# A change to a kernel

A Trainium2 kernel in raw Bass for eight cores. Each change is traced through the code before it is run; then its result is given, and at the end why.

## The inputs

From the reference program:

~~~python
kernel_name = 'mk_prb_d1_jaxref_1024_ab427d'
def setup_inputs(seed: int = 0):
    np.random.seed(seed)
    _w = jnp.asarray
    def _L0_attn_setup():
        import jax, jax.numpy as jnp
        import numpy as np
        import math
        D_MODEL = 1024
        EMB = 1024
        key = jax.random.key(seed)
        ks = jax.random.split(key, 9)
        s = 1.0 / math.sqrt(EMB)
        x = jax.random.normal(ks[0], (4, 2048, EMB), dtype=jnp.float32)
        W1 = jax.random.uniform(ks[1], (EMB, EMB), minval=-s, maxval=s)
        b1 = jax.random.uniform(ks[2], (EMB,), minval=-s, maxval=s)
        W2 = jax.random.uniform(ks[3], (EMB, EMB), minval=-s, maxval=s)
        b2 = jax.random.uniform(ks[4], (EMB,), minval=-s, maxval=s)
        W3 = jax.random.uniform(ks[5], (EMB, EMB), minval=-s, maxval=s)
        b3 = jax.random.uniform(ks[6], (EMB,), minval=-s, maxval=s)
        W4 = jax.random.uniform(ks[7], (EMB, EMB), minval=-s, maxval=s)
        b4 = jax.random.uniform(ks[8], (EMB,), minval=-s, maxval=s)
        return {'x': x, 'W1': W1, 'b1': b1, 'W2': W2, 'b2': b2, 'W3': W3, 'b3': b3, 'W4': W4, 'b4': b4}
    _L0_attn_in = _L0_attn_setup()
    def _L0_ffn_setup():
        import jax, jax.numpy as jnp
        import numpy as np
        OUT_FEATURES = 512
        IN_FEATURES = 512
        def _unfold_tt(G1, G2):
            W = jnp.einsum('abcd,cefg->abefdg', G1, G2)
            return W.reshape(OUT_FEATURES, IN_FEATURES)
        key = jax.random.key(seed)
        ks = jax.random.split(key, 5)
        std = np.sqrt(2.0 / IN_FEATURES).astype(np.float32)
        x = jax.random.normal(ks[0], (8, 4096, 2 * IN_FEATURES), dtype=jnp.float32)
        G1_R = jax.random.uniform(ks[1], (1, 32, 4, 32), jnp.float32, -std, std)
        G2_R = jax.random.uniform(ks[2], (4, 16, 1, 16), jnp.float32, -std, std)
        G1_I = jax.random.uniform(ks[3], (1, 32, 4, 32), jnp.float32, -std, std)
        G2_I = jax.random.uniform(ks[4], (4, 16, 1, 16), jnp.float32, -std, std)
        bias_real = jnp.zeros((OUT_FEATURES,), jnp.float32)
        bias_imag = jnp.zeros((OUT_FEATURES,), jnp.float32)
        return {'x': x, 'G1_R': G1_R, 'G2_R': G2_R, 'G1_I': G1_I, 'G2_I': G2_I, 'bias_real': bias_real, 'bias_imag': bias_imag}
    _L0_ffn_in = _L0_ffn_setup()
    _d = {
        "L0_attn_x": _L0_attn_in["x"],
        "L0_attn_W1": _L0_attn_in["W1"],
        "L0_attn_b1": _L0_attn_in["b1"],
        "L0_attn_W2": _L0_attn_in["W2"],
        "L0_attn_b2": _L0_attn_in["b2"],
        "L0_attn_W3": _L0_attn_in["W3"],
        "L0_attn_b3": _L0_attn_in["b3"],
        "L0_attn_W4": _L0_attn_in["W4"],
        "L0_attn_b4": _L0_attn_in["b4"],
        "L0_ffn_G1_R": _L0_ffn_in["G1_R"],
        "L0_ffn_G2_R": _L0_ffn_in["G2_R"],
        "L0_ffn_G1_I": _L0_ffn_in["G1_I"],
        "L0_ffn_G2_I": _L0_ffn_in["G2_I"],
        "L0_ffn_bias_real": _L0_ffn_in["bias_real"],
        "L0_ffn_bias_imag": _L0_ffn_in["bias_imag"],
    }
    _x0 = _d["L0_attn_x"]
    _d["L0_attn_x"] = jax.random.normal(jax.random.fold_in(jax.random.key(seed), 1), (8, 4096, 1024), dtype=_x0.dtype)
    del _x0
    return _d
~~~

## The kernel

This version passes the check below.

~~~python
import numpy as np
import concourse.bass as bass
import concourse.mybir as mybir
from concourse.bass_utils import run_bass_kernel_spmd
from contextlib import ExitStack
F32 = mybir.dt.float32
BF16 = mybir.dt.bfloat16
AF = mybir.ActivationFunctionType
ALU = mybir.AluOpType
AX = mybir.AxisListType
D = 1024
NCORES = 8
SCALE = 0.03125
T = 4096
NT = T // 128
NTB = T // 512
NGRP = NT // 4
AFOLD = 13
NPE = 8
def build_nc():
    nc = bass.Bass("TRN2", target_bir_lowering=False,
                   dynamic_dma_scratch_size=8192)
    x_d = nc.dram_tensor("x", [T, D], F32, kind="ExternalInput").ap()
    w1_d = nc.dram_tensor("W1", [D, D], F32, kind="ExternalInput").ap()
    b1_d = nc.dram_tensor("b1", [D], F32, kind="ExternalInput").ap()
    w2_d = nc.dram_tensor("W2", [D, D], F32, kind="ExternalInput").ap()
    b2_d = nc.dram_tensor("b2", [D], F32, kind="ExternalInput").ap()
    w3_d = nc.dram_tensor("W3", [D, D], F32, kind="ExternalInput").ap()
    b3_d = nc.dram_tensor("b3", [D], F32, kind="ExternalInput").ap()
    w4_d = nc.dram_tensor("W4", [D, D], F32, kind="ExternalInput").ap()
    b4_d = nc.dram_tensor("b4", [D], F32, kind="ExternalInput").ap()
    g1r_d = nc.dram_tensor("G1R", [1, 32, 4, 32], F32, kind="ExternalInput").ap()
    g2r_d = nc.dram_tensor("G2R", [4, 16, 1, 16], F32, kind="ExternalInput").ap()
    g1i_d = nc.dram_tensor("G1I", [1, 32, 4, 32], F32, kind="ExternalInput").ap()
    g2i_d = nc.dram_tensor("G2I", [4, 16, 1, 16], F32, kind="ExternalInput").ap()
    br_d = nc.dram_tensor("brl", [512], F32, kind="ExternalInput").ap()
    bi_d = nc.dram_tensor("bim", [512], F32, kind="ExternalInput").ap()
    out_d = nc.dram_tensor("out", [T, D], F32, kind="ExternalOutput").ap()
    es = ExitStack()
    E = es.enter_context
    XT = E(nc.sbuf_tensor("XT", [128, 8, T], BF16))
    V = E(nc.sbuf_tensor("V", [128, NT, D], BF16))
    A = E(nc.sbuf_tensor("A", [128, 8, D], BF16))
    Wf = E(nc.sbuf_tensor("Wf", [128, 4, 1536], BF16))
    S = E(nc.sbuf_tensor("S", [128, 2048], F32))
    Et = E(nc.sbuf_tensor("Et", [128, 4096], BF16))
    ET = E(nc.sbuf_tensor("ET", [128, 2, 32, 128], BF16))
    GT = E(nc.sbuf_tensor("GT", [128, 8, 512], BF16))
    xr = E(nc.sbuf_tensor("xr", [128, 2, D], F32))
    cb = E(nc.sbuf_tensor("cb", [128, D], F32))
    ub = E(nc.sbuf_tensor("ub", [128, D], F32))
    XS = E(nc.sbuf_tensor("XS", [128, 4, 128], BF16))
    junk = E(nc.sbuf_tensor("junk", [128, D], BF16))
    b1c = E(nc.sbuf_tensor("b1c", [128, 8], BF16))
    cc = E(nc.sbuf_tensor("cc", [128, 9], F32))
    su = E(nc.sbuf_tensor("su", [128, 1], F32))
    nsc = E(nc.sbuf_tensor("nsc", [128, 1], F32))
    rstd = E(nc.sbuf_tensor("rstd", [128, NT], F32))
    nmr = E(nc.sbuf_tensor("nmr", [128, NT], F32))
    c2 = E(nc.sbuf_tensor("c2", [128, NT], F32))
    mx8 = E(nc.sbuf_tensor("mx8", [128, 8], F32))
    mxv = E(nc.sbuf_tensor("mxv", [128, 1], F32))
    mxr = E(nc.sbuf_tensor("mxr", [128, 1], F32))
    rraw = E(nc.sbuf_tensor("rraw", [128, 1], F32))
    rrow = E(nc.sbuf_tensor("rrow", [128, 1], F32))
    ngm = E(nc.sbuf_tensor("ngm", [128, 1], F32))
    r8 = E(nc.sbuf_tensor("r8", [128, 2, 2], F32))
    rsm = E(nc.sbuf_tensor("rsm", [128, 1], F32))
    rrv = E(nc.sbuf_tensor("rrv", [128, 1], F32))
    xg = [S[:, 0:1024], S[:, 1024:2048], xr[:, 0, :], Et[:, 2048:4096].bitcast(F32)]
    b4_in = xr[:, 1, :]
    bias_in = xr[:, 1, :]
    W3raw = V[:, 8:16, :]
    W4raw = V[:, 16:24, :]
    W2raw = V[:, 24:32, :]
    W2T = XT[:, :, 3072:4096]
    W1raw = A
    W1T = V[:, 24:32, :]
    W3T = XT[:, :, 3072:4096]
    W4half = [W4raw[:, :, 0:512], W4raw[:, :, 512:1024]]
    W34 = ET[:, :, :, :].rearrange("p a b c -> p (a b c)").rearrange("p (k n) -> p k n", k=8)
    ident = XS[:, 0, :]
    bn6 = XS[:, 1, 0:96].bitcast(F32).rearrange("p (s n) -> p s n", s=4)
    bn2 = XS[:, 1, 96:112].bitcast(F32).rearrange("p (s n) -> p s n", s=4)
    vep = XS[:, 1, 112:120].bitcast(F32).unsqueeze(2)
    sd1 = XS[:, 1, 120:128].bitcast(F32).unsqueeze(2)
    xnn = [Et[:, 0:1024], Et[:, 1024:2048]]
    aflat = A[:, :, :].rearrange("p a n -> p (a n)").bitcast(F32)
    g1e = [aflat[:, 512 * ri:512 * (ri + 1)].rearrange("p (q d g) -> p q d g", q=4, d=8)
           for ri in range(2)]
    g2e = [aflat[0:64, 1024 + 128 * ri:1152 + 128 * ri].rearrange("p (d g) -> p d g", d=8)
           for ri in range(2)]
    g1x = [Wf[:, :, 1024 + 256 * ri:1280 + 256 * ri].bitcast(F32)
           .rearrange("p q (b c) -> p q b c", b=32) for ri in range(2)]
    g2x = [junk[:, 128 * ri:128 * (ri + 1)].bitcast(F32).rearrange("p (c e) -> p c e", c=4)
           for ri in range(2)]
    identF = aflat[:, 2432:2560]
    g1n = [aflat[:, 2560 + 32 * ri:2592 + 32 * ri] for ri in range(2)]
    g2n = [aflat[0:64, 2624 + 16 * ri:2640 + 16 * ri] for ri in range(2)]
    bn8 = aflat[0:24, 2656:2784]
    gtf = GT[:, :, :].rearrange("p a n -> p (a n)").bitcast(F32)
    wacc, wtmp = [gtf[:, 1024 * v:1024 * (v + 1)]
                  .rearrange("p (q b e) -> p q b e", q=2, b=32) for v in range(2)]
    rep = ub[:, :].bitcast(BF16).rearrange("p (s j n) -> p s j n", s=2, j=8)
    b2rep = rep[:, 0]
    b3rep = rep[:, 1]
    ring = E(nc.psum_tensor("ring", [128, 2048], F32))
    po = E(nc.psum_tensor("po", [128, 1024], F32))
    pf = E(nc.psum_tensor("pf", [128, 1024], F32))
    bank = [ring[:, 512 * b:512 * (b + 1)] for b in range(4)]
    pt = [bank[b].bitcast(BF16).rearrange("p (j n) -> p j n", j=8) for b in range(2)]
    big = [po, pf]
    obank = [po[:, 0:512], po[:, 512:1024], pf[:, 0:512], pf[:, 512:1024]]
    fold = ([(m, 0) for m in range(4)] + [(8, 0)] + [(m, 0) for m in range(4, 8)]
            + [(8, 1)] + [(m, 1) for m in range(8)])
    last = [pf[:, 0:512], po[:, 512:1024]]
    gps = [bank[2], bank[3]]
    g2ps = [bank[2][:, 0:64], bank[2][:, 64:128]]
    bps = bank[2][:, 128:152]
    def sem(name):
        return E(nc.semaphore(name))
    s_gtp, s_w3tp, s_w34m = sem("gtp"), sem("w3tp"), sem("w34m")
    s_xtp, s_vmm, s_w2tp = sem("xtp"), sem("vmm"), sem("w2tp")
    s_cm, s_am, s_ubm = sem("cm"), sem("am"), sem("ubm")
    s_gmm, s_smm, s_pv, s_pvl = sem("gmm"), sem("smm"), sem("pv"), sem("pvl")
    s_k1, s_k2, s_k3 = sem("k1"), sem("k2"), sem("k3")
    s_pt = [sem("pt0"), sem("pt1")]
    s_idf, s_g1e, s_rep, s_cbe = sem("idf"), sem("g1e"), sem("rep"), sem("cbe")
    s_wdv = sem("wdv")
    s_bns, s_bna, s_vep, s_nmr = sem("bns"), sem("bna"), sem("vep"), sem("nmr")
    s_c, s_ub, s_su, s_c2 = sem("c"), sem("ub"), sem("su"), sem("c2")
    s_smx, s_mxc, s_rraw, s_rrow = sem("smx"), sem("mxc"), sem("rraw"), sem("rrow")
    s_mxr, s_ngm, s_rs = sem("mxr"), sem("ngm"), sem("rs")
    s_add1, s_add2, s_add3 = sem("add1"), sem("add2"), sem("add3")
    s_rr, s_cmb = sem("rr"), sem("cmb")
    s_g2e, s_g1x, s_g2x = sem("g2e"), sem("g1x"), sem("g2x")
    s_ln, s_rstd, s_w34e = sem("ln"), sem("rstd"), sem("w34e")
    s_vev, s_ae, s_gev, s_scp, s_exp = sem("vev"), sem("ae"), sem("gev"), sem("scp"), sem("exp")
    s_id, s_nsc, s_lnap, s_wsum, s_cba = sem("id"), sem("nsc"), sem("lnap"), sem("wsum"), sem("cba")
    s_xs = sem("xs")
    d_g1 = [sem("d_g1r"), sem("d_g1i")]
    d_g2, d_bb, d_bc = sem("d_g2"), sem("d_bb"), sem("d_bc")
    d_w1t = [sem(f"d_w1t{k}") for k in range(4)]
    d_w2 = [sem(f"d_w2{k}") for k in range(4)]
    d_w1 = [sem(f"d_w1{k}") for k in range(4)]
    d_w4a = [sem(f"d_w4a{k}") for k in range(4)]
    d_w4b = sem("d_w4b")
    d_w3 = [sem(f"d_w3{k}") for k in range(8)]
    d_xg = [sem(f"d_xg{k}") for k in range(4)]
    d_xt = [sem("d_xt0"), sem("d_xt1")]
    d_xr = [sem("d_xr0"), sem("d_xr1")]
    d_t = [sem("d_t0"), sem("d_t1")]
    d_out = [sem("d_out0"), sem("d_out1")]
    def step_groups(k):
        w2 = [("w2", k - 1)] if 1 <= k < 9 else []
        return ([("xn", k + 2)] if k + 2 < NPE else []) + w2
    groups = ([("w3", m) for m in range(8)] + [("xn", 0), ("xn", 1)]
              + [g for k in range(NT) for g in step_groups(k)])
    seq = {g: q for q, g in enumerate(groups)}
    def turned(k):
        if k < NPE:
            q = seq["xn", k]
            return s_pt[q % 2], q // 2 + 1
        return d_xt[k % 2], 16 * ((k - NPE) // 2 + 1)
    def rows(k):
        return slice(k * 128, (k + 1) * 128)
    def sync_program(e):
        for ri, g1 in enumerate((g1r_d, g1i_d)):
            e.dma_start(g1n[ri], bass.AP(g1.tensor, 0, [[32, 128], [1, 32]])
                        ).then_inc(d_g1[ri], 16)
        e.wait_ge(d_w4b, 16)
        for k in range(4):
            e.dma_start(xg[k], x_d[rows(k), :]).then_inc(d_xg[k], 16)
        for k in range(NT):
            e.wait_ge(s_lnap, k + 1)
            if k >= NPE:
                if k == 24:
                    e.wait_ge(s_am, 16)
                e.dma_start_transpose(XT[:, :, rows(k)], xnn[k % 2]).then_inc(d_xt[k % 2], 16)
            if k + 4 < NT:
                e.dma_start(xg[k % 4], x_d[rows(k + 4), :]).then_inc(d_xg[k % 4], 16)
            if k in (11, 13, 15, 17):
                p = (k - 11) // 2
                if p == 0:
                    e.wait_ge(s_w2tp, 8)
                e.wait_ge(d_w1[p], 16)
                for m in (2 * p, 2 * p + 1):
                    e.dma_start_transpose(W1T[:, :, rows(m)], W1raw[:, m, :]
                                          ).then_inc(d_w1t[p], 16)
            if k == 22:
                e.dma_start(b4_in, bass.AP(b4_d.tensor, 0, [[0, 128], [1, 1024]])
                            ).then_inc(d_bb, 16)
            elif k == 27:
                e.wait_ge(s_cbe, 1)
                e.dma_start(bias_in[:, 0:512], bass.AP(br_d.tensor, 0, [[0, 128], [1, 512]])
                            ).then_inc(d_bb, 16)
                e.dma_start(bias_in[:, 512:1024], bass.AP(bi_d.tensor, 0, [[0, 128], [1, 512]])
                            ).then_inc(d_bb, 16)
        e.wait_ge(s_lnap, NT)
        e.dma_start(xr[:, 0, :], x_d[rows(0), :]).then_inc(d_xr[0], 16)
        e.wait_ge(s_cbe, 2)
        e.dma_start(xr[:, 1, :], x_d[rows(1), :]).then_inc(d_xr[1], 16)
        for i in range(NT):
            if i == 0:
                e.wait_ge(s_vmm, NT)
            elif i >= 2:
                e.wait_ge(s_pv, i - 1)
            for h in (1, 0):
                e.wait_ge(s_exp, 2 * i + 2 - h)
                e.dma_start_transpose(
                    ET[:, i % 2, 16 * h:16 * h + 16, :],
                    Et[:, 2048 * h:2048 * (h + 1)]).then_inc(d_t[h], 16)
            if i >= 1:
                o = i - 1
                e.wait_ge(s_cmb, o + 1)
                e.dma_start(out_d[rows(o), :], xr[:, o % 2, :]).then_inc(d_out[o % 2], 16)
                if i + 1 < NT:
                    e.wait_ge(d_out[o % 2], 16 * (o // 2 + 1))
                    e.dma_start(xr[:, o % 2, :], x_d[rows(i + 1), :]
                                ).then_inc(d_xr[o % 2], 16)
        o = NT - 1
        for h in range(2):
            e.wait_ge(s_cmb, NT + h)
            e.dma_start(out_d[rows(o), h * 512:(h + 1) * 512],
                        xr[:, o % 2, h * 512:(h + 1) * 512]).then_inc(d_out[o % 2], 16)
        e.wait_ge(d_out[0], 16 * (NT // 2))
        e.wait_ge(d_out[1], 16 * (NT // 2 + 1))
    def gpsimd_program(e):
        def load_pair(dst, src, k, done):
            e.dma_start(dst[:, 2 * k:2 * k + 2, :],
                        src[256 * k:256 * (k + 1), :]
                        .rearrange("(c p) n -> p c n", p=128)).then_inc(done, 16)
        def load_row(m):
            e.dma_start(W3raw[:, m, :], w3_d[rows(m), :]).then_inc(d_w3[m], 16)
        load_row(0)
        e.memset(ident[:, :], 0.0).then_inc(s_id, 1)
        e.wait_ge(s_id, 1)
        e.affine_select(out=ident[:, :], in_=ident[:, :],
                        compare_op=ALU.not_equal, fill=1.0, base=0,
                        pattern=[[-1, 128]], channel_multiplier=1).then_inc(s_id, 1)
        for m in range(1, 4):
            load_row(m)
        for p in range(4):
            load_pair(W4half[0], w4_d[:, 0:512], p, d_w4a[p])
        for m in range(4, 8):
            load_row(m)
        e.dma_start(W4half[1], w4_d[:, 512:1024].rearrange("(c p) n -> p c n", p=128)
                    ).then_inc(d_w4b, 16)
        load_pair(W2raw, w2_d, 0, d_w2[0])
        load_pair(W2raw, w2_d, 1, d_w2[1])
        e.memset(nsc[:, :], -SCALE).then_inc(s_nsc, 1)
        def ln_apply(k):
            e.wait_ge(s_nmr, k + 1)
            if k >= NPE + 2:
                e.wait_ge(d_xt[k % 2], 16 * ((k - NPE) // 2))
            elif k >= 2:
                e.wait_ge(s_xtp, k - 1)
            e.tensor_scalar(xnn[k % 2], xg[k % 4], rstd[:, k:k + 1], nmr[:, k:k + 1],
                            ALU.mult, ALU.add).then_inc(s_lnap, 1)
        for k in range(NT):
            ln_apply(k)
            if k in (1, 2):
                load_pair(W2raw, w2_d, k + 1, d_w2[k + 1])
            elif k in (4, 5, 6, 7):
                if k == 4:
                    e.wait_ge(s_gtp, 4)
                n = k - 4
                load_pair(W1raw, w1_d, n, d_w1[n])
        e.wait_ge(s_wdv, 28)
        e.tensor_tensor(Wf[:, :, 1024:1536], Wf[:, :, 0:512], Wf[:, :, 512:1024],
                        ALU.add).then_inc(s_wsum, 1)
        e.wait_ge(s_wsum, 1)
        e.tensor_tensor(Wf[:, :, 512:1024], Wf[:, :, 512:1024], Wf[:, :, 0:512],
                        ALU.subtract).then_inc(s_wsum, 1)
        e.wait_ge(s_cbe, 2)
        for i in range(NT):
            if i == 0:
                e.wait_ge(*turned(NPE - 2))
                e.wait_ge(*turned(NPE - 1))
                e.wait_ge(*turned(NT - 2))
                e.wait_ge(*turned(NT - 1))
            else:
                e.wait_ge(s_k1, i)
            e.tensor_tensor(XS[:, :, :], XT[:, 0:4, rows(i)], XT[:, 4:8, rows(i)],
                            ALU.add).then_inc(s_xs, 1)
            e.wait_ge(s_rraw, i + 1)
            e.tensor_tensor(xr[:, i % 2, :], xr[:, i % 2, :], cb[:, :],
                            ALU.add).then_inc(s_cba, 1)
    def vector_program(e):
        def stats(k):
            s = k % 4
            e.wait_ge(d_xg[k % 4], 16 * (k // 4 + 1))
            e.bn_stats(bn6[:, s, 0:6], xg[k % 4][:, 0:512]).then_inc(s_bns, 1)
            e.bn_stats(bn6[:, s, 6:12], xg[k % 4][:, 512:1024]).then_inc(s_bns, 1)
            e.wait_ge(s_bns, 2 * k + 2)
            e.bn_aggr(bn2[:, s, :], bn6[:, s, :]).then_inc(s_bna, 1)
            e.wait_ge(s_bna, k + 1)
            e.tensor_scalar_add(vep[:, s, :], bn2[:, s, 1:2], 1e-5).then_inc(s_vep, 1)
        def shift(k):
            e.wait_ge(s_rstd, k + 1)
            e.tensor_scalar(nmr[:, k:k + 1], bn2[:, k % 4, 0:1], rstd[:, k:k + 1], -1.0,
                            ALU.mult, ALU.mult).then_inc(s_nmr, 1)
        def evict_group(g):
            kind, n = g
            if seq[g] % 2:
                return
            e.wait_ge({"w3": s_w3tp, "xn": s_xtp, "w2": s_w2tp}[kind], n + 1)
            dst = {"w3": W3T, "xn": XT, "w2": W2T}[kind]
            e.tensor_copy(dst[:, :, rows(n)], pt[0]).then_inc(s_pt[0], 1)
        def step(k):
            if k + 3 < NT:
                shift(k + 3)
            for g in step_groups(k):
                evict_group(g)
            if k + 4 < NT:
                stats(k + 4)
        def weight_op(n):
            chunk, i = divmod(n, 7)
            ri, qp = divmod(chunk, 2)
            ws = [128, 2, 32, 16]
            qs = slice(2 * qp, 2 * qp + 2)
            if n:
                e.wait_ge(s_wdv, n)
            if i == 0 or i % 2 == 1:
                c = (i + 1) // 2
                e.tensor_tensor(wtmp if i else wacc,
                                g1x[ri][:, qs, :, c].unsqueeze(3).broadcast_to(ws),
                                g2x[ri][:, c, :].unsqueeze(1).unsqueeze(1).broadcast_to(ws),
                                ALU.mult).then_inc(s_wdv, 1)
            else:
                dst = (Wf[:, qs, 512 * ri:512 * (ri + 1)]
                       .rearrange("p q (b e) -> p q b e", b=32))
                e.tensor_tensor(dst if i == 6 else wacc, wacc, wtmp, ALU.add
                                ).then_inc(s_wdv, 1)
        e.wait_ge(s_id, 2)
        e.tensor_copy(identF, ident[:, :]).then_inc(s_idf, 1)
        for ri in range(2):
            e.wait_ge(d_g1[ri], 16)
            e.tensor_copy(g1e[ri], g1n[ri].rearrange("p (q d) -> p q d", q=4)
                          .unsqueeze(3).broadcast_to([128, 4, 8, 16])).then_inc(s_g1e, 1)
        evict_group(("w3", 0))
        evict_group(("w3", 2))
        e.wait_ge(s_gtp, 4)
        for ri in range(2):
            e.tensor_copy(g2x[ri].rearrange("p c e -> p (c e)"), g2ps[ri]).then_inc(s_g2x, 1)
        e.tensor_copy(b1c[:, :], bps[:, 0:8]).then_inc(s_rep, 1)
        for s in range(2):
            e.tensor_copy(rep[:, s], bps[:, 8 * s + 8:8 * s + 16].unsqueeze(2)
                          .broadcast_to([128, 8, 128])).then_inc(s_rep, 1)
        e.wait_ge(s_g2x, 2)
        e.wait_ge(s_g1x, 2)
        for n in range(4):
            weight_op(n)
        evict_group(("w3", 4))
        for n in range(4, 7):
            weight_op(n)
        evict_group(("w3", 6))
        stats(0)
        stats(1)
        shift(0)
        stats(2)
        shift(1)
        evict_group(("xn", 0))
        shift(2)
        stats(3)
        for k in range(NT):
            step(k)
            if k == 10:
                e.wait_ge(s_cm, 1)
                e.tensor_copy(cc[:, :], bank[2][:, 0:9]).then_inc(s_c, 1)
            if 10 <= k < 17:
                weight_op(2 * k - 13)
                weight_op(2 * k - 12)
            elif 17 <= k < 24:
                weight_op(k + 4)
            if k == AFOLD + 8:
                for h in range(2):
                    e.wait_ge(s_ubm, 2)
                    e.tensor_copy(ub[:, 512 * h:512 * (h + 1)], bank[2 + h]).then_inc(s_ub, 1)
                e.wait_ge(s_ub, 2)
                e.reduce_sum(su[:, :], ub[:, :], axis=AX.X).then_inc(s_su, 1)
            if k == 24:
                e.wait_ge(d_bb, 16)
                e.wait_ge(s_w34e, 10)
                e.tensor_add(cb[:, :], cb[:, :], b4_in).then_inc(s_cbe, 1)
            elif k == 28:
                e.wait_ge(d_bb, 48)
                e.wait_ge(s_cbe, 1)
                e.tensor_add(cb[:, :], cb[:, :], bias_in).then_inc(s_cbe, 1)
        e.wait_ge(s_su, 1)
        e.wait_ge(s_nmr, NT)
        e.tensor_scalar(c2[:, :], nmr[:, :], su[:, 0:1], cc[:, 8:9],
                        ALU.mult, ALU.add).then_inc(s_c2, 1)
        def add_k12(i):
            s = i % 2
            e.wait_ge(s_cba, i + 1)
            e.wait_ge(s_k2, i + 1)
            e.tensor_add(xr[:, s, 512:1024], xr[:, s, 512:1024], pf[:, 512:1024]
                         ).then_inc(s_add2, 1)
            e.wait_ge(s_k1, i + 1)
            e.wait_ge(s_add2, i + 1)
            both = xr[:, s, :].rearrange("p (h n) -> p h n", h=2)
            e.tensor_add(both, both, pf[:, 0:512].unsqueeze(1).broadcast_to([128, 2, 512])
                         ).then_inc(s_add1, 1)
        def sub_k3(i):
            s = i % 2
            e.wait_ge(s_k3, i + 1)
            e.wait_ge(s_add1, i + 1)
            e.tensor_sub(xr[:, s, 0:512], xr[:, s, 0:512], pf[:, 512:1024]
                         ).then_inc(s_add3, 1)
        def combine(o):
            e.wait_ge(s_exp, 2 * o + 2)
            e.reduce_sum(rsm[:, :], r8[:, o % 2, :], axis=AX.X).then_inc(s_rs, 1)
            e.wait_ge(s_rs, o + 1)
            e.reciprocal(rrv[:, :], rsm[:, :]).then_inc(s_rr, 1)
            e.wait_ge(s_rr, o + 1)
            e.wait_ge(s_add3, o + 1)
        e.wait_ge(s_nsc, 1)
        e.wait_ge(s_c2, 1)
        for i in range(NT):
            for tb in range(NTB):
                e.wait_ge(s_smm, NTB * i + tb + 1)
                e.reduce_max(mx8[:, tb:tb + 1], bank[tb % 4], axis=AX.X).then_inc(s_smx, 1)
                if tb == (6 if i == 1 else 2) and i >= 1:
                    sub_k3(i - 1)
                if tb == 6:
                    e.wait_ge(d_xr[i % 2], 16 * (i // 2 + 1))
                    e.scalar_tensor_tensor(junk[:, :], xr[:, i % 2, :], 1.0, ub[:, :],
                                           ALU.mult, ALU.mult,
                                           accum_out=rraw[:, :]).then_inc(s_rraw, 1)
                    e.wait_ge(s_rraw, i + 1)
                    e.tensor_scalar(rrow[:, :], rraw[:, :], rstd[:, i:i + 1],
                                    c2[:, i:i + 1], ALU.mult, ALU.add).then_inc(s_rrow, 1)
            e.wait_ge(s_smx, NTB * (i + 1))
            e.reduce_max(mxv[:, :], mx8[:, :], axis=AX.X).then_inc(s_mxc, 1)
            e.wait_ge(s_mxc, i + 1)
            e.wait_ge(s_rrow, i + 1)
            e.tensor_add(mxr[:, :], mxv[:, :], rrow[:, :]).then_inc(s_mxr, 1)
            e.wait_ge(s_mxr, i + 1)
            if i >= 1:
                e.wait_ge(s_exp, 2 * i)
            e.scalar_tensor_tensor(ngm[:, :], mxr[:, :], rrow[:, 0:1], nsc[:, :],
                                   ALU.subtract, ALU.mult).then_inc(s_ngm, 1)
            add_k12(i)
            if i >= 1:
                o = i - 1
                combine(o)
                e.wait_ge(s_pv, o + 1)
                e.scalar_tensor_tensor(xr[:, o % 2, :], po[:, :], rrv[:, 0:1],
                                       xr[:, o % 2, :], ALU.mult, ALU.add).then_inc(s_cmb, 1)
        o = NT - 1
        sub_k3(o)
        combine(o)
        for h in range(2):
            hs = slice(h * 512, (h + 1) * 512)
            e.wait_ge(s_pvl, h + 1)
            e.scalar_tensor_tensor(xr[:, o % 2, hs], last[h], rrv[:, 0:1],
                                   xr[:, o % 2, hs], ALU.mult, ALU.add).then_inc(s_cmb, 1)
    def scalar_program(e):
        def ln_rstd(k):
            e.wait_ge(s_vep, k + 1)
            e.activation(sd1[:, k % 4, :], vep[:, k % 4, :], AF.Ln).then_inc(s_ln, 1)
            e.wait_ge(s_ln, k + 1)
            e.activation(rstd[:, k:k + 1], sd1[:, k % 4, :], AF.Exp,
                         scale=-0.5).then_inc(s_rstd, 1)
        def evict_group(g):
            kind, n = g
            if seq[g] % 2 == 0:
                return
            e.wait_ge({"w3": s_w3tp, "xn": s_xtp, "w2": s_w2tp}[kind], n + 1)
            dst = {"w3": W3T, "xn": XT, "w2": W2T}[kind]
            e.activation(dst[:, :, rows(n)], pt[1], AF.Identity).then_inc(s_pt[1], 1)
        def evict_v(k):
            e.wait_ge(s_vmm, k + 1)
            e.activation(V[:, k, :], big[(k + 1) % 2][:, :], AF.Identity).then_inc(s_vev, 1)
        def step(k):
            if k >= 1:
                evict_v(k - 1)
            for g in step_groups(k):
                evict_group(g)
            if AFOLD <= k < AFOLD + 8:
                for n in (2 * (k - AFOLD), 2 * (k - AFOLD) + 1):
                    e.wait_ge(s_am, n + 1)
                    e.activation(A[:, k - AFOLD, 512 * (n % 2):512 * (n % 2 + 1)],
                                 bank[2 + n % 2], AF.Identity).then_inc(s_ae, 1)
            if k + 4 < NT:
                ln_rstd(k + 4)
        def evict_g(g):
            for c in range(8):
                e.wait_ge(s_gmm, 8 * g + c + 1)
                if c == 0:
                    if g == 0:
                        e.wait_ge(s_wdv, 28)
                        e.wait_ge(s_c, 1)
                    else:
                        e.wait_ge(s_smm, NTB * 4 * g)
                e.activation(GT[:, c, :], bank[c % 4], AF.Identity,
                             bias=cc[:, c:c + 1]).then_inc(s_gev, 1)
        def evict_w34(n0, n1):
            for n in range(n0, n1):
                m, h = fold[n]
                hs = slice(512 * h, 512 * (h + 1))
                e.wait_ge(s_w34m, n + 1)
                e.activation(W34[:, m, hs] if m < 8 else cb[:, hs], obank[n % 4],
                             AF.Identity).then_inc(s_w34e, 1)
        for ri, g2 in enumerate((g2r_d, g2i_d)):
            e.dma_start(g2n[ri], bass.AP(g2.tensor, 0, [[16, 64], [1, 16]])).then_inc(d_g2, 16)
        for s, b_d in enumerate((b1_d, b2_d, b3_d)):
            e.dma_start(bn8[8 * s:8 * s + 8, :], bass.AP(b_d.tensor, 0, [[128, 8], [1, 128]])
                        ).then_inc(d_bc, 16)
        for ri in range(2):
            e.wait_ge(s_gtp, ri + 1)
            e.activation(g1x[ri], gps[ri].rearrange("p (q b c) -> p q b c", q=4, b=32),
                         AF.Identity).then_inc(s_g1x, 1)
        e.wait_ge(d_g2, 32)
        for ri in range(2):
            e.activation(g2e[ri], g2n[ri].unsqueeze(1).broadcast_to([64, 8, 16]),
                         AF.Identity).then_inc(s_g2e, 1)
        evict_group(("w3", 1))
        evict_group(("w3", 3))
        evict_w34(0, 5)
        evict_group(("w3", 5))
        evict_w34(5, 7)
        evict_group(("w3", 7))
        evict_w34(7, 12)
        ln_rstd(0)
        evict_w34(12, 14)
        ln_rstd(1)
        evict_w34(14, 16)
        ln_rstd(2)
        evict_w34(16, 18)
        ln_rstd(3)
        evict_group(("xn", 1))
        for k in range(NT - 1):
            step(k)
            if k == NT - 2:
                evict_g(0)
        evict_v(NT - 2)
        for i in range(NT):
            for tb in range(4):
                e.wait_ge(s_smx, NTB * i + tb + 1)
                if i >= 1 and tb == 0:
                    e.wait_ge(s_exp, 2 * i)
                e.activation(S[:, tb * 512:(tb + 1) * 512], bank[tb],
                             AF.Identity).then_inc(s_scp, 1)
            e.wait_ge(s_ngm, i + 1)
            if i >= 1:
                e.wait_ge(d_t[1], 16 * i)
            e.activation(Et[:, 2048:4096], ring[:, :], AF.Exp, bias=ngm[:, 0:1],
                         scale=SCALE, accum_out=r8[:, i % 2, 1:2]).then_inc(s_exp, 1)
            if i >= 1:
                e.wait_ge(d_t[0], 16 * i)
            e.wait_ge(s_scp, 4 * i + 4)
            e.activation(Et[:, 0:2048], S[:, :], AF.Exp, bias=ngm[:, 0:1],
                         scale=SCALE, accum_out=r8[:, i % 2, 0:1]).then_inc(s_exp, 1)
            if i == 0:
                evict_v(NT - 1)
            if i % 4 == 3 and i + 1 < NT:
                evict_g(i // 4 + 1)
    def tensor_program(e):
        def turn(g):
            kind, n = g
            q = seq[g]
            if kind == "xn":
                e.wait_ge(s_lnap, n + 1)
                src, done = xnn[n % 2], s_xtp
            else:
                d_w, raw, done = {"w3": (d_w3[n], W3raw, s_w3tp),
                                  "w2": (d_w2[n // 2], W2raw, s_w2tp)}[kind]
                e.wait_ge(d_w, 16)
                src = raw[:, n, :]
            if q >= 2:
                e.wait_ge(s_pt[q % 2], q // 2)
            for j in range(8):
                tp = e.transpose(pt[q % 2][:, j, :], src[:, rows(j)], ident[:, :])
            tp.then_inc(done, 1)
        def v_half(k, h):
            if h == 0:
                e.wait_ge(*turned(k))
                if k == 0:
                    e.wait_ge(s_w34e, 18)
                else:
                    e.wait_ge(s_vev, k - 1)
            for j in range(8):
                mm = e.matmul(big[(k + 1) % 2][:, h * 512:(h + 1) * 512],
                              XT[:, j, rows(k)], W34[:, j, h * 512:(h + 1) * 512],
                              start=(j == 0), stop=(j == 7))
            if h == 1:
                mm.then_inc(s_vmm, 1)
        def g_group(g):
            for c in range(8):
                if c >= 4:
                    e.wait_ge(s_gev, 8 * g + c - 3)
                elif g >= 1:
                    e.wait_ge(s_exp, 2 * (4 * g - 1) + 1)
                elif c == 0:
                    e.wait_ge(s_ae, 16)
                    for k in (0, 1):
                        e.wait_ge(s_pt[k], (len(groups) - 1 - k) // 2 + 1)
                    e.wait_ge(s_ub, 2)
                for k in range(8):
                    mm = e.matmul(bank[c % 4], A[:, k, rows(c)],
                                  XT[:, k, g * 512:(g + 1) * 512],
                                  start=(k == 0), stop=(k == 7))
                mm.then_inc(s_gmm, 1)
        e.wait_ge(s_idf, 1)
        for ri in range(2):
            e.wait_ge(s_g1e, ri + 1)
            for q in range(4):
                mm = e.matmul(gps[ri][:, rows(q)],
                              g1e[ri][:, q].rearrange("p d g -> p (d g)"), identF,
                              start=True, stop=True)
            mm.then_inc(s_gtp, 1)
        for m in range(4):
            turn(("w3", m))
        e.wait_ge(d_bc, 48)
        e.wait_ge(s_g1x, 1)
        e.matmul(bps, bn8, identF[0:24, 0:24], start=True, stop=True).then_inc(s_gtp, 1)
        e.wait_ge(s_g2e, 2)
        for ri in range(2):
            mm = e.matmul(g2ps[ri], g2e[ri].rearrange("p d g -> p (d g)"), identF[0:64, 0:64],
                          start=True, stop=True)
        mm.then_inc(s_gtp, 1)
        for p in range(4):
            e.wait_ge(d_w4a[p], 16)
            for m in range(4):
                if p == 0:
                    e.wait_ge(s_pt[m % 2], m // 2 + 1)
                for j in (2 * p, 2 * p + 1):
                    mm = e.matmul(obank[m], W3T[:, j, rows(m)], W4half[0][:, j, :],
                                  start=(j == 0), stop=(j == 7))
                if p == 3:
                    mm.then_inc(s_w34m, 1)
        def fold34(n0, n1):
            for n in range(n0, n1):
                m, h = fold[n]
                if h == 1:
                    e.wait_ge(d_w4b, 16)
                if m < 8:
                    e.wait_ge(s_pt[m % 2], m // 2 + 1)
                else:
                    e.wait_ge(s_rep, 3)
                e.wait_ge(s_w34e, n - 3)
                for j in range(8):
                    mm = e.matmul(obank[n % 4],
                                  W3T[:, j, rows(m)] if m < 8 else b3rep[:, j, :],
                                  W4half[h][:, j, :], start=(j == 0), stop=(j == 7))
                mm.then_inc(s_w34m, 1)
        turn(("w3", 4))
        fold34(4, 5)
        turn(("w3", 5))
        fold34(5, 6)
        turn(("w3", 6))
        fold34(6, 7)
        turn(("w3", 7))
        fold34(7, 16)
        turn(("xn", 0))
        fold34(16, 17)
        turn(("xn", 1))
        fold34(17, 18)
        def small_c():
            for b in range(2):
                e.wait_ge(s_pt[b], (len(groups) - 1 - b) // 2 + 1)
            for m in range(8):
                for j in range(8):
                    e.matmul(bank[2][:, m:m + 1], W2T[:, j, rows(m)], b1c[:, j:j + 1],
                             start=(j == 0), stop=(j == 7))
            for j in range(8):
                mm = e.matmul(bank[2][:, 8:9], b2rep[:, j, :], b1c[:, j:j + 1],
                              start=(j == 0), stop=(j == 7))
            mm.then_inc(s_cm, 1)
        def a_block(m):
            e.wait_ge(d_w1t[m // 2], 32)
            for h in range(2):
                if m >= 1:
                    e.wait_ge(s_ae, 2 * m + h - 1)
                elif h == 0:
                    e.wait_ge(s_c, 1)
                for j in range(8):
                    mm = e.matmul(bank[2 + h], W1T[:, j, rows(m)],
                                  W2T[:, j, h * 512:(h + 1) * 512],
                                  start=(j == 0), stop=(j == 7))
                mm.then_inc(s_am, 1)
        def u_row():
            for h in range(2):
                e.wait_ge(s_ae, 15 + h)
                for j in range(8):
                    mm = e.matmul(bank[2 + h], b2rep[:, j, :],
                                  W1T[:, j, h * 512:(h + 1) * 512],
                                  start=(j == 0), stop=(j == 7))
                mm.then_inc(s_ubm, 1)
        for k in range(NT - 1):
            for g in step_groups(k):
                turn(g)
            if AFOLD <= k < AFOLD + 8:
                a_block(k - AFOLD)
            if k == NT - 2:
                g_group(0)
            v_half(k, 0)
            v_half(k, 1)
            if k == 9:
                small_c()
            elif k == AFOLD + 7:
                u_row()
        def scores(i, blocks):
            for tb in blocks:
                if i == 0 and tb == NTB - 1:
                    e.wait_ge(*turned(NT - 2))
                    e.wait_ge(*turned(NT - 1))
                if tb == 0 and i % 4 == 0:
                    e.wait_ge(s_gev, 8 * (i // 4) + 8)
                if tb >= 4:
                    e.wait_ge(s_scp, 4 * i + tb - 3)
                elif tb == 0 and i % 4 != 0:
                    e.wait_ge(s_exp, 2 * (i - 1) + 1)
                for c in range(8):
                    mm = e.matmul(bank[tb % 4], GT[:, c, rows(i % 4)],
                                  XT[:, c, tb * 512:(tb + 1) * 512],
                                  start=(c == 0), stop=(c == 7))
                mm.then_inc(s_smm, 1)
        def ffn12(i):
            if i == 0:
                e.wait_ge(s_wsum, 2)
                e.wait_ge(s_vev, NT - 1)
            else:
                e.wait_ge(s_add3, i)
            for c in range(4):
                mm = e.matmul(pf[:, 512:1024], XT[:, c, rows(i)], Wf[:, c, 512:1024],
                              start=(c == 0), stop=(c == 3))
            mm.then_inc(s_k2, 1)
            e.wait_ge(s_xs, i + 1)
            if i >= 1:
                e.wait_ge(s_add1, i)
            for c in range(4):
                mm = e.matmul(pf[:, 0:512], XS[:, c, :], Wf[:, c, 0:512],
                              start=(c == 0), stop=(c == 3))
            mm.then_inc(s_k1, 1)
        def ffn3(i):
            e.wait_ge(s_add2, i + 1)
            for c in range(4):
                mm = e.matmul(pf[:, 512:1024], XT[:, 4 + c, rows(i)], Wf[:, c, 1024:1536],
                              start=(c == 0), stop=(c == 3))
            mm.then_inc(s_k3, 1)
        def values(i, h):
            if h == 1:
                if i == 0:
                    e.wait_ge(s_vev, NT)
                else:
                    e.wait_ge(s_cmb, i)
            e.wait_ge(d_t[h], 16 * (i + 1))
            for tj in range(16 * h, 16 * h + 16):
                for v in range(2):
                    mm = e.matmul(po[:, v * 512:(v + 1) * 512], ET[:, i % 2, tj, :],
                                  V[:, tj, v * 512:(v + 1) * 512],
                                  start=(tj == 16), stop=(tj == 15))
            if h == 0:
                mm.then_inc(s_pv, 1)
        for i in range(NT):
            scores(i, range(4))
            if i == 1:
                ffn3(0)
            scores(i, range(4, NTB))
            if i == 0:
                v_half(NT - 1, 0)
                v_half(NT - 1, 1)
            ffn12(i)
            if i >= 1:
                values(i - 1, 1)
                ffn3(i)
            if i % 4 == 3 and i + 1 < NT:
                g_group(i // 4 + 1)
            if i >= 1:
                values(i - 1, 0)
        e.wait_ge(s_add1, NT)
        e.wait_ge(d_t[1], 16 * NT)
        e.wait_ge(d_t[0], 16 * NT)
        for h in range(2):
            if h == 1:
                e.wait_ge(s_cmb, NT - 1)
            for tj in range(32):
                mm = e.matmul(last[h], ET[:, 1, tj, :], V[:, tj, h * 512:(h + 1) * 512],
                              start=(tj == 0), stop=(tj == 31))
            mm.then_inc(s_pvl, 1)
    with nc.Block() as block:
        block.sync(sync_program)
        block.gpsimd(gpsimd_program)
        block.vector(vector_program)
        block.tensor(tensor_program)
        block.scalar(scalar_program)
    es.close()
    nc.finalize()
    return nc
def kernel(L0_attn_x, L0_attn_W1, L0_attn_b1, L0_attn_W2, L0_attn_b2,
           L0_attn_W3, L0_attn_b3, L0_attn_W4, L0_attn_b4,
           L0_ffn_G1_R, L0_ffn_G2_R, L0_ffn_G1_I, L0_ffn_G2_I,
           L0_ffn_bias_real, L0_ffn_bias_imag):
    x = np.ascontiguousarray(np.asarray(L0_attn_x, dtype=np.float32))
    assert x.shape == (NCORES, T, D)
    c32 = lambda a: np.ascontiguousarray(np.asarray(a, dtype=np.float32))
    shared = {
        "W1": c32(L0_attn_W1), "b1": c32(L0_attn_b1),
        "W2": c32(L0_attn_W2), "b2": c32(L0_attn_b2),
        "W3": c32(L0_attn_W3), "b3": c32(L0_attn_b3),
        "W4": c32(L0_attn_W4), "b4": c32(L0_attn_b4),
        "G1R": c32(L0_ffn_G1_R), "G2R": c32(L0_ffn_G2_R),
        "G1I": c32(L0_ffn_G1_I), "G2I": c32(L0_ffn_G2_I),
        "brl": c32(L0_ffn_bias_real), "bim": c32(L0_ffn_bias_imag),
    }
    nc = build_nc()
    in_maps = [dict(shared, x=np.ascontiguousarray(x[b])) for b in range(NCORES)]
    res = run_bass_kernel_spmd(nc, in_maps, core_ids=list(range(NCORES)))
    out = np.stack([res.results[b]["out"] for b in range(NCORES)], axis=0)
    return out.astype(np.float32)
~~~

## The check

Each version is built for the chip and then run in the instruction-level simulator with its race detector on. The run must end, and the outputs must be finite and agree with the reference within bounds. A version can fail by a data race, a semaphore race, a deadlock, NaN or inf, wrong values, a read of memory that it has not written, or a refusal by the build. The simulator fills memory that was never written with NaN and refuses most reads of bytes that still belong to an earlier tile.

## Change 1, to the kernel above

~~~diff
--- before.py
+++ after.py
@@ -508,15 +508,15 @@
         for s, b_d in enumerate((b1_d, b2_d, b3_d)):
             e.dma_start(bn8[8 * s:8 * s + 8, :], bass.AP(b_d.tensor, 0, [[128, 8], [1, 128]])
                         ).then_inc(d_bc, 16)
-        for ri in range(2):
-            e.wait_ge(s_gtp, ri + 1)
-            e.activation(g1x[ri], gps[ri].rearrange("p (q b c) -> p q b c", q=4, b=32),
-                         AF.Identity).then_inc(s_g1x, 1)
         e.wait_ge(d_g2, 32)
         for ri in range(2):
             e.activation(g2e[ri], g2n[ri].unsqueeze(1).broadcast_to([64, 8, 16]),
                          AF.Identity).then_inc(s_g2e, 1)
         evict_group(("w3", 1))
+        for ri in range(2):
+            e.wait_ge(s_gtp, ri + 1)
+            e.activation(g1x[ri], gps[ri].rearrange("p (q b c) -> p q b c", q=4, b=32),
+                         AF.Identity).then_inc(s_g1x, 1)
         evict_group(("w3", 3))
         evict_w34(0, 5)
         evict_group(("w3", 5))
@@ -603,6 +603,8 @@
                                   XT[:, k, g * 512:(g + 1) * 512],
                                   start=(k == 0), stop=(k == 7))
                 mm.then_inc(s_gmm, 1)
+        turn(("w3", 0))
+        turn(("w3", 1))
         e.wait_ge(s_idf, 1)
         for ri in range(2):
             e.wait_ge(s_g1e, ri + 1)
@@ -611,8 +613,8 @@
                               g1e[ri][:, q].rearrange("p d g -> p (d g)"), identF,
                               start=True, stop=True)
             mm.then_inc(s_gtp, 1)
-        for m in range(4):
-            turn(("w3", m))
+        turn(("w3", 2))
+        turn(("w3", 3))
         e.wait_ge(d_bc, 48)
         e.wait_ge(s_g1x, 1)
         e.matmul(bps, bn8, identF[0:24, 0:24], start=True, stop=True).then_inc(s_gtp, 1)
~~~

### Trace

1. The diff, in order.
   - Scalar: the two `g1x` evictions (read banks 2 and 3, write `Wf[:, :, 1024:1536]`, wait `s_gtp`, increment `s_g1x`) move below the `g2e` copies and `evict_group(("w3", 1))`.
   - Tensor, before `e.wait_ge(s_idf, 1)`: `turn(("w3", 0))` and `turn(("w3", 1))` are inserted. They read `W3raw` and `ident`, write `pt[0]` and `pt[1]` (banks 0 and 1), wait `d_w3[0]` and `d_w3[1]`, and increment `s_w3tp`.
   - Tensor, after the `gps` matmuls: the loop over four turns becomes turns 2 and 3.

2. Scalar order: can it stall? The queue is now the DMAs, `d_g2` at 32, `g2e` twice, `s_w3tp` at 2, then `s_gtp` at 1 and 2. Tensor reaches `s_w3tp` = 2 from its first two turns, which need only `d_w3[0]` and `d_w3[1]`. It then needs `s_idf` 1 and `s_g1e` 1 and 2, from vector. Vector reaches those after `s_id` 2 and `d_g1`, ahead of its own `evict_group(("w3", 0))`. Tensor's turn 2 (q=2) waits `s_pt[0]` at 1 from vector; turn 3 (q=3) waits `s_pt[1]` at 1 from scalar's group 1, now ahead of `g1x`. No cycle.

3. PSUM after the move. `gps[0]` is bank 2 and `gps[1]` bank 3, while the turns use banks 0 and 1. `bps` writes bank 2 columns 128:152 after `e.wait_ge(s_g1x, 1)`, so the `g1x[0]` read of bank 2 has completed. `g1x[1]` may still read bank 3, which `bps` and `g2ps` leave alone. The first write to bank 3 after that is in `a_block(0)`, behind `s_c`; vector waited `s_g1x` 2 long before it incremented that. Closed by those waits.

4. The small operands. `g2e` writes `aflat[0:64, 1024:1280]`, disjoint from `g2n` at 2624:2656, and tensor waits `s_g2e` 2 before reading it. `W1raw` loads over `A` wait `s_gtp` 4, which follows all matmuls reading `g1e`, `g2e` and `bn8`. Vector still waits `s_g1x` 2 before `weight_op(0)`. Nothing is open here.

5. The inserted turns: who writes what they read? For turn 0, q=0, so `if q >= 2` adds no wait. The sole wait is `e.wait_ge(d_w, 16)` on `d_w3[0]`. The instruction then is `e.transpose(pt[q % 2][:, j, :], src[:, rows(j)], ident[:, :])`, j from 0 to 7. The raw rows V[:, 8, :] are covered by `d_w3[0]`. The other operand is `ident = XS[:, 0, :]`.

6. Who orders `ident`? Its writers are on gpsimd: `e.memset(ident[:, :], 0.0).then_inc(s_id, 1)`, a wait on `s_id` 1, and `e.affine_select(...)` with `s_id` going to 2. In the earlier text tensor began with `e.wait_ge(s_idf, 1)`; `s_idf` is incremented by vector's copy into `identF`, itself behind `e.wait_ge(s_id, 2)`. That chain covered every transpose. Turn 0 now stands in front of it.

7. Could `d_w3[0]` stand in for that chain? gpsimd issues `load_row(0)` first and then the memset. The increment of `d_w3[0]` to 16 says that this DMA's data has landed; it was issued before either `ident` write and depends on neither. The Trainium skill's DMA page gives the completion semaphore as the ordering that a DMA offers, for its own data. Therefore the 16 can arrive before, during or after `affine_select`. The DMA's roughly 2 µs fixed cost probably lets the two small writes finish first in time, but no wait states that.

8. Does turn 1 help turn 0? `load_row(1)` is issued after `affine_select` in the queue, and `d_w3[1]` is awaited only in turn 1, after turn 0's eight transposes are in tensor's stream. It cannot order them. Tensor has no earlier wait of any kind, so no other path exists from gpsimd's `s_id` or vector's `s_idf` to turn 0.

9. Result of the pair: gpsimd writes `XS[:, 0, :]`, tensor reads the same 256 bytes on each partition, and nothing orders them. If the read came early it would see unwritten memory; if late, values would be right. The missing order holds on either timing.

10. Remaining places: turns 2 and 3 come after `s_idf`, so their `ident` reads are ordered. `s_w3tp` has only tensor as incrementer and still counts 1 to 8. Shapes are the same as before, and no new space is used.

11. Weighing: the unordered `ident` read in turn 0 is certain on every schedule, and the race detector should meet it at the first transpose. An actual NaN read would need the DMA to beat two short gpsimd instructions, so it ranks below. No deadlock or bank conflict was found. The forecast is a data race on `ident`.

Verdict before the run: it fails with a data race (chance of passing: 4 in 100).

### Result

The version failed with a data race.

~~~text
RaceCondition: Single-core race (core 0)
READ(XS) without proper synchronization with prior op WRITE(XS) which is Pool instruction #7, but this READ is only synchronized with Pool instructions through #4.
Prior Instruction I-451 :  PL TensorScalarAffineSelect out=[dt.bfloat16@XS_set:[[512, 128], [1, 128]]] in=[R[Pool_val_1065353216_452], dt.bfloat16@XS_set:[[512, 128], [1, 128]]] base=0 pattern=[[-1, 128]] channel_multiplier=1 compare_op=AluOpType.not_equal fill_value=nan  update:S[id]++1
Current Instruction I-2552 :  PE Matmult out=[dt.bfloat16@ring_set:[[4096, 128], [1, 128]]] in=[dt.bfloat16@XS_set:[[512, 128], [1, 128]], dt.bfloat16@V_set+8192:[[32768, 128], [1, 128]]] start_tensor_calc=True stop_tensor_calc=True is_transpose=True tile_size=(128, 128) tile_position=(0, 0) 
~~~

## Trying a fix

Steps 5 to 9 found this fault. I-451 is the gpsimd `affine_select` filling `ident` in `XS`; I-2552 is the `ring` transpose of turn 0, whose other operand `V` at +8192 is row block 8. A repair is for tensor to wait for `s_id` at 2.

~~~diff
--- before.py
+++ after.py
@@ -604,4 +604,5 @@
                                   start=(k == 0), stop=(k == 7))
                 mm.then_inc(s_gmm, 1)
+        e.wait_ge(s_id, 2)
         turn(("w3", 0))
         turn(("w3", 1))
~~~

Both `ident` writes increment `s_id`, so 2 is reached only once `affine_select` has completed, and every transpose now follows it. gpsimd waits for no other engine before that count, so no cycle arises. The early turns and late `g1x` copies stay. The risk is a second fault in the reordered copies; `g2ps` and `bps` touch only bank 2 after `s_g1x` 1, and bank 3 is rewritten only behind `s_c`, so that risk is small. Chance of passing: 95 in 100.

The patched version passed the check.

The run confirms that a wait on `s_id` at 2 ahead of turn 0 ends the reported race, and that the reordered `g1x` and `g2e` copies pass with it; the patched version was not run on a chip. The patch cures the fault. It gives up only the overlap of the two early turns with the `ident` writes: they still precede the `s_idf` wait. The same wait covers turn 1.

## Why change 1 failed

The rule, from the Trainium skill's overview (engines run their own streams and synchronize only through semaphores), is that the `ident` reads need a semaphore path from their last writer. Before the change `e.wait_ge(s_idf, 1)` opened tensor's stream and gave it. A chip is exposed too: an early transpose would read stale bytes or the memset's zeros as its identity. The DMA's fixed cost of about 2 µs makes that unlikely in time, but nothing guarantees it (not run).

The trace in hindsight. The forecast was right, and steps 5 to 7 decided it. Step 9 leaves out one case: a read between the memset and the `affine_select` would see zeros. For the same reason step 11 is wrong that a NaN read needs the DMA to beat two gpsimd instructions: it needs only to beat the memset. Step 8 stops at turn 0; turn 1 likely has the same gap, since `load_row(1)` is issued behind `affine_select` without waiting for it, and the added wait covers it. The pass of the patched version supports the no-deadlock reading of step 2 and the PSUM reading of step 3 in the simulator, as the reordered `g1x` evictions stay in place.

To carry over. When work is hoisted above a wait, list each operand of the hoisted instructions, constants such as a transpose identity included, and find a semaphore path to its last writer. A DMA's completion proves nothing about compute issued after it on the same queue.
